# A change to a kernel

A Trainium2 kernel in raw Bass. Each change is traced through the code before it is run; then its result is given, and at the end why.

## The inputs

The reference program's inputs, by name, type and shape:

~~~text
x: float32 [8, 1024, 512]
condB_zX: float32 [8]
condB_zY: float32 [8]
condB_zR: float32 [8]
itok_B_0_2: int32 [8]
itok_B_0_7: int32 [8]
itok_B_0_6: int32 [8]
L1_cond_W1: float32 [512, 128]
L1_cond_b1: float32 [128]
L1_cond_v: float32 [128]
L2_cond_weight: float32 [8, 512, 512]
L2_cond_bias: float32 [8, 512]
L3_cond_down_w: float32 [8, 512, 128]
L3_cond_down_b: float32 [8, 128]
L3_cond_up_w: float32 [8, 128, 512]
L3_cond_up_b: float32 [8, 512]
L3_cond_ln_g: float32 [8, 512]
L3_cond_ln_b: float32 [8, 512]
~~~

## The kernel

This version passes the check below. Parts that the changes do not touch are left out, as marked.

~~~python
from contextlib import ExitStack
import numpy as np
import concourse.bass as bass
from concourse import mybir
F32 = mybir.dt.float32
F32R = mybir.dt.float32r
I32 = mybir.dt.int32
ALU = mybir.AluOpType
ACT = mybir.ActivationFunctionType
AX = mybir.AxisListType
P = 128
BIG = -1.0e30
EPS = 1e-5
TABLE = 7
Z_X, Z_Y, CENTRE, MINUS_R, IS_PREFIX, IS_POSTFIX, IS_CLOZE = range(7)
def wait_past(eng, sem, count):
    if isinstance(count, int) and count <= 0:
        return
    eng.wait_ge(sem, count)
class Chain:
    def __init__(self, sem, per_batch):
        self.sem, self.per_batch, self.n = sem, per_batch, 0
    def start(self):
        assert self.n in (0, self.per_batch)
# ... lines 25 to 28 left out
    def wait(self, eng, batch):
        eng.wait_ge(self.sem, batch * self.per_batch + self.n)
def build(nc, x, condB_zX, condB_zY, condB_zR, itok_B_0_2, itok_B_0_7, itok_B_0_6,
          L1_W1, L1_b1, L1_v, L2_w, L2_b, L3_dw, L3_db, L3_uw, L3_ub, L3_g, L3_b, out):
    B, S, D = x.shape
# ... lines 34 to 36 left out
    NC = NJ // 2
# ... lines 38 to 43 left out
    with ExitStack() as ctx:
# ... lines 45 to 57 left out
        raw3 = sb("raw3", [P, 3, B])
        iota_i = sb("iota_i", [P, NJ], I32)
        tok_i = sb("tok_i", [P, B], I32)
        tok_f = sb("tok_f", [P, B])
        table = sb("table", [P, TABLE, B])
        xn = sb("xn", [P, NC, 2, D + 2])
        xu = sb("xu", [P, NC, 2, D])
        xd = sb("xd", [P, 2, 2, D])
        cur = sb("cur", [P, TABLE])
# ... lines 67 to 152 left out
        cur_ready = sem("cur_ready")
# ... lines 154 to 157 left out
        c_done = sem("c_done")
# ... lines 159 to 216 left out
        dve_opening = sem("dve_opening")
# ... lines 218 to 221 left out
        x_loaded = [sem(f"x_loaded{c}") for c in range(NC)]
        below_added = [sem(f"below_added{c}") for c in range(NC)]
        base_stored = [sem(f"base_stored{i}") for i in range(XB)]
        stored = [sem(f"stored{i}") for i in range(OB)]
        CREDIT = NJ
        LAST, FIRST_LAST = B - 1, 2
        SEEDED = (3, 4, 5, 6)
        CONST_DMAS, SCALAR_DMAS, CONST_MADE = 3, 4, 3
        X_DMAS = [5] + [2] * (NC - 1)
        BELOW_DMAS = [1] * (NC - 1) + [4]
        def before(t, ring):
            return t - ring if t >= ring else max(u for u in range(NJ) if u % ring == t % ring) - NJ
        def half(h):
# ... lines 235 to 240 stand in the diff
            for i in range(B - 2):
                program(i, i + 1, i + 2, 1 - i % 2)
            program(B - 2, B - 1, None, 1)
            program(B - 1, None, None, 0)
        block = ctx.enter_context(nc.Block())
        @block.sync
        def _(sp):
            def col(a):
                return a.rearrange("(p o) -> p o", o=1)
            def spread(a):
                return a.rearrange("(o b) -> o b", o=1).to_broadcast([P, B])
            def load_scalars():
                for q, z in enumerate((condB_zX, condB_zY, condB_zR)):
# ... lines 254 to 268 left out
            def load_x(n, c):
                r0, size = c * 2 * P, 2 * P
                wait_past(sp, l0_done, NC * (n - 1) + c + 1)
# ... lines 272 to 289 left out
            def load_rows(n):
# ... lines 291 to 300 left out
            def load_linear(n):
                subject = token(itok_B_0_7, n, NSUB)
                profile = token(itok_B_0_6, n, NPROF)
                wait_past(sp, wt_ps, 3 * n)
                wait_past(sp, bz_ps, n)
                sp.dma_start(wn[:, :, :], L2_w[bass.ds(subject, 1), :, :].rearrange(
                    "s (k p) h -> p (s k) h", p=P)).then_inc(wt_loaded, 16)
                sp.dma_start(wd[:, :, :], L3_dw[bass.ds(profile, 1), :, :].rearrange(
                    "s (k p) h -> p (s k) h", p=P)).then_inc(wt_loaded, 16)
                sp.dma_start(b_col[:, :], L2_b[bass.ds(subject, 1), :].rearrange(
                    "s (k p) -> p (s k)", p=P), allow_slow_non_contiguous=True).then_inc(wt_loaded, 16)
                wait_past(sp, bz_ready, n)
                sp.dma_start(bd_col[:, :], L3_db[bass.ds(profile, 1), :].rearrange("s p -> p s")
                             ).then_inc(wt_loaded, 16)
            def load_scale(n, q):
                profile = token(itok_B_0_6, n, NPROF)
# ... lines 317 to 328 stand in the diff
            load_first(1)
            load_first(2)
            load_first(3)
            load_constants()
            load_linear(0)
            sp.wait_ge(rows_summed, 1)
            load_rows(0)
            load_scale(0, 0)
# ... lines 337 to 347 stand in the diff
            def link(ins):
                own[0] += 1
                ins.then_inc(pool_own, 1)
                pool.wait_ge(pool_own, own[0])
            def diagonals():
                link(pool.memset(strip, 0.0))
                pool.affine_select(out=strip, in_=strip, compare_op=ALU.not_equal, fill=1.0, base=1,
                                   pattern=[[-1, P + 2]], channel_multiplier=1).then_inc(strip_made, 1)
                link(pool.memset(ends, 0.0))
                link(pool.affine_select(out=ends, in_=ends, compare_op=ALU.not_equal, fill=1.0, base=0,
                                        pattern=[[-1, NJ], [S, P]], channel_multiplier=1))
                pool.affine_select(out=ends, in_=ends, compare_op=ALU.not_equal, fill=1.0,
                                   base=-NJ - S * (P - 1), pattern=[[-1, NJ], [S, P]],
# ... lines 361 to 382 left out
            def add_below(m, c):
# ... lines 384 to 392 left out
                if c == NC - 1:
# ... lines 394 to 399 left out
            def left_and_right(m, c):
                pool.wait_ge(halo, NC * m + c + 1)
                wait_past(pool, l0_done, NC * m + c - 1)
                pool.tensor_tensor(xd[:, c % 2, :, :], xn[:, c, :, 0:D], xn[:, c, :, 2:D + 2],
                                   ALU.add).then_inc(pool_a, 1)
# ... lines 405 to 409 left out
            def bias_rest(n, q):
# ... lines 411 to 416 left out
            def root(b, t):
                r = t % OB
                pool.wait_ge(ve_ready, NJ * b + t + 1)
                pool.tensor_tensor(rstd[:, r:r + 1], ve[:, r:r + 1], minus_half[:, :],
                                   ALU.pow).then_inc(rstd_ready, 1)
            def finish(b, t):
                pool.wait_ge(scaled, NJ * b + t + 1)
                pool.wait_ge(base_stored[t % XB], 16 * (NJ // XB * b + t // XB) + 32)
                pool.dma_start(out[bass.ds(b, 1), blk(t), :].rearrange("b p d -> p (b d)"),
                               o_sb[:, t % OB, :], accum_op=ALU.add).then_inc(stored[t % OB], 16)
            def rest_up(n, q):
                pool.wait_ge(wuh_ready, n + 1)
                pool.tensor_tensor(wul[:, q, :], wu[:, :], wuh[:, q, :].bitcast(F32),
                                   ALU.subtract).then_inc(wul_ready, 1)
            def rest_x2(n, q, k):
                pool.wait_ge(x2h_ready, KD * n + k + 1)
# ... lines 433 to 438 stand in the diff
                    finish(b, 0)
                    root(b, 2)
                    finish(b, 1)
                    for t in range(3, NJ):
                        root(b, t)
                    return
                if n is None and b is None:
                    for c in range(NC):
                        first_left_and_right(c)
                    constants()
# ... lines 449 to 503 stand in the diff
            diagonals()
            run(pool, program)
        @block.tensor
        def _(pe):
            mm = pe.matmul
            def split_product(dst, parts, first, last):
                for q, (lhs, rhs) in enumerate(parts):
                    ins = mm(dst, lhs, rhs, start=first and q == 0, stop=last and q == len(parts) - 1,
                             skip_group_check=True)
                return ins
            def transpose_x1(n, q, c):
                pe.wait_ge(l0_done, NC * n + c + 1)
                wait_past(pe, *((wtl_ready, 3 * n - 2), (wtl_ready, 3 * n), (x1t_ready, NC * n + 1),
                                (x1t_ready, NC * n + 2))[c])
# ... lines 518 to 533 left out
            def score_hidden(n, q, h):
                pe.wait_ge(x1t_ready, NC * n + 2 * h + 2)
# ... lines 536 to 542 left out
            def spread_scores(n, h):
                pe.wait_ge(th_ready, 2 * n + h + 1)
                pe.wait_ge(x1t_ready, NC * n + 3)
# ... lines 546 to 765 left out
        def _(act):
            def copy(dst, src):
                return act.activation(dst, src, ACT.Identity)
            def reflect(m, c):
                act.wait_ge(x_loaded[c], 16 * X_DMAS[c] * m + 16)
                copy(xn[:, c, :, 0:D + 2:D + 1], xn[:, c, :, 2:D:D - 3]).then_inc(halo, 1)
            def scale_rows(m, c):
                act.wait_ge(cur_ready, m + 1)
                act.wait_ge(below_added[c], 16 * BELOW_DMAS[c] * m)
                act.activation(xu[:, c, :, :], xu[:, c, :, :], ACT.Identity,
                               scale=cur[:, Z_Y:Z_Y + 1]).then_inc(scaled_rows, 1)
            def scale_sides(c):
                act.wait_ge(pool_a, c + 1)
                act.activation(xu[:, c, :, :], xd[:, c % 2, :, :], ACT.Identity,
                               scale=cur[:, Z_X:Z_X + 1]).then_inc(scaled_rows, 1)
            def first_centre(c):
                act.wait_ge(cur_ready, 1)
                wait_past(act, l0_done, c - 1)
                act.activation(own0[:, c % 2, :, :], xn[:, c, :, 1:D + 1], ACT.Identity,
                               bias=cur[:, CENTRE:CENTRE + 1], scale=cur[:, MINUS_R:MINUS_R + 1]
                               ).then_inc(c_done, 1)
            def centre(m, c):
                act.wait_ge(around, NC * (m - 1) + c + 1)
                act.activation(xd[:, c % 2, :, :], xn[:, c, :, 1:D + 1], ACT.Identity,
                               bias=cur[:, CENTRE:CENTRE + 1], scale=cur[:, MINUS_R:MINUS_R + 1]
                               ).then_inc(c_done, 1)
            def keep_x1t(n, q, c):
                act.wait_ge(xt_ps, NC * n + c + 1)
                wait_past(act, y_ps, NJ * (n - 2) + 2 * c + 2)
                pair = (pair_b, pair_a)[c % 2]
                copy(x1t[q][:, :, c * 2 * P:(c + 1) * 2 * P],
                     pair[:, :].rearrange("p (k q) -> p k q", k=KD)).then_inc(x1t_ready, 1)
            def hidden(n, h):
                wait_past(act, p_mm, KD * n)
                act.wait_ge(h_ps, 2 * n + h + 1)
                act.activation(th[:, half(h)], hidden_ps[h], ACT.Tanh,
                               bias=b1_col[:, 0:1]).then_inc(th_ready, 1)
            def small_exps(n):
                act.wait_ge(arg_ready, n + 1)
                wait_past(act, g_ps, n)
                act.activation(EX, ARG, ACT.Exp).then_inc(ex_ready, 1)
            def row_exps(n):
                act.wait_ge(negm_ready, n + 1)
                for j in range(NJ):
                    ins = act.activation(pn[:, blk(j)], pn[:, blk(j)], ACT.Exp, bias=NEGM[:, j:j + 1],
                                         accum_out=ZD[:, j:j + 1])
                ins.then_inc(p_exp, 1)
            def round_v(n):
                act.wait_ge(v_ps, n + 1)
                wait_past(act, z_ps, 2 * n)
                copy(vh[:, :, :], pair_a[:, 0:KD * P].rearrange("p (k q) -> p k q", k=KD)
                     ).then_inc(vh_ready, 1)
            def round_w(n, part):
                lo, hi = W_PARTS[part][0], W_PARTS[part][-1] + 1
                act.wait_ge(wt_ps, 3 * n + part + 1)
                wait_past(act, y_ps, NJ * n)
                copy(wth[:, lo:hi, :], w_ps[part].rearrange("p (k q) -> p k q", k=hi - lo)
                     ).then_inc(wth_ready, 1)
            def round_up(n, q):
                act.wait_ge(up_loaded, 16 * n + 16)
                wait_past(act, y_free, NJ * (n - 1) + CREDIT)
                copy(wuh[:, q, :], wu[:, :]).then_inc(wuh_ready, 1)
            def round_bias(n, q):
                act.wait_ge(row_loaded, 96 * n + 96)
                wait_past(act, y_free, NJ * (n - 1) + CREDIT)
                copy(bias[:, q, :], rows[:, :]).then_inc(bias_h, 1)
            def keep_p(n, h):
                act.wait_ge(pt_ps, 2 * n + h + 1)
                if h == 0:
                    copy(pt[:, :, P], E_ROW)
                copy(pt[:, 4 * h:4 * h + 4, 0:P], pair_a[:, half(h)].rearrange("p (j l) -> p j l", l=P)
                     ).then_inc(pt_ready, 1)
            def keep_alpha(n):
                act.wait_ge(al_ps, n + 1)
                wait_past(act, x2s, KD * NG * n)
                copy(alb[:, :], pair_b[:, :]).then_inc(alb_ready, 1)
            def round_x2(n, q, k):
                act.wait_ge(x2s, NG * (KD * n + k + 1))
                copy(x2h[q][:, k, :], x2f[:, k % 2, :]).then_inc(x2h_ready, 1)
            def adapter_relu(n, h):
# ... lines 846 to 852 left out
            def keep_bias(n):
                act.wait_ge(bias_ps, n + 1)
                copy(bias_all[:, :], ys[2][:, :]).then_inc(bias_kept, 1)
            def seed(b, t):
                act.wait_ge(y_free, NJ * b + before(t, YB) + 1 + CREDIT)
                copy(ys[t % YB][:, :], bias_all[:, :]).then_inc(y_seeded, 1)
            def keep_x3(b, t):
                act.wait_ge(y_ps, NJ * b + t + 1)
                act.wait_ge(base_stored[t % XB], 16 * (NJ // XB * b + t // XB) + 16)
                copy(x3[:, t % XB, :], ys[t % YB][:, :]).then_inc(x3_ready, 1)
            def scale(b, t):
                o = o_sb[:, t % OB, :]
                act.wait_ge(rstd_ready, NJ * b + t + 1)
                act.wait_ge(y_free, NJ * b + t + 1 + CREDIT)
                act.activation(o, o, ACT.Identity, scale=rstd[:, t % OB:t % OB + 1]).then_inc(scaled, 1)
            def store_base(b, t):
                act.wait_ge(x3_ready, NJ * b + t + 1)
                act.dma_start(out[bass.ds(b, 1), blk(t), :].rearrange("b p d -> p (b d)"),
                              x3[:, t % XB, :]).then_inc(base_stored[t % XB], 16)
            def keep_last_x3(t):
                act.wait_ge(y_ps, NJ * LAST + t + 1)
                if t - XB >= FIRST_LAST:
                    act.wait_ge(last_sum, t - XB - FIRST_LAST + 1)
                else:
                    act.wait_ge(base_stored[t % XB], 16 * (NJ // XB * LAST + t // XB) + 16)
                copy(x3[:, t % XB, :], ys[t % YB][:, :]).then_inc(x3_ready, 1)
            def store_last(t):
# ... lines 880 to 885 stand in the diff
                    seed(b, 4)
                    keep_last_x3(3)
                    scale(b, 1)
                    seed(b, 5)
                    keep_last_x3(4)
                    seed(b, 6)
                    store_last(2)
                    for t in range(5, NJ):
                        keep_last_x3(t)
                        store_last(t - 2)
                    store_last(NJ - 2)
                    store_last(NJ - 1)
                    return
                if n is None and b is None:
                    reflect(m, 0)
                    first_centre(0)
                    reflect(m, 1)
                    scale_sides(0)
                    first_centre(1)
                    reflect(m, 2)
                    scale_sides(1)
                    reflect(m, 3)
                    first_centre(2)
                    scale_sides(2)
                    keep_x1t(m, 1 - q, 0)
                    scale_sides(3)
                    first_centre(3)
                    keep_x1t(m, 1 - q, 1)
                    keep_x1t(m, 1 - q, 2)
                    hidden(m, 0)
                    keep_x1t(m, 1 - q, 3)
                    round_up(m, 1 - q)
# ... lines 918 to 1015 stand in the diff
            for q in range(OB):
                direct = len([t for t in range(FIRST_LAST, NJ) if t % OB == q])
                act.wait_ge(stored[q], 16 * (B * NJ // OB - direct) + 16)
                act.wait_ge(last_stored[q], 16 * direct)
        @block.vector
        def _(dve):
            opening = Chain(dve_opening, 3)
            front = Chain(dve_front, 21)
            back = Chain(dve_back, NJ)
            def by_j(a):
                return a.rearrange("p (a b) -> p a b", b=NJ)
            def make_table():
                made = [0]
# ... lines 1029 to 1044 left out
                zx, zy, zr = (raw3[:, q, :] for q in range(3))
                link(dve.tensor_copy(tok_f[:, :], tok_i[:, :]))
                link(dve.tensor_copy(table[:, Z_X:Z_Y + 1, :], raw3[:, 0:2, :]))
                link(dve.tensor_scalar(table[:, MINUS_R, :], zr, -1.0, None, ALU.mult))
                link(dve.tensor_scalar(table[:, IS_PREFIX, :], tok_f[:, :], 0.0, None, ALU.is_equal))
                link(dve.tensor_scalar(table[:, IS_POSTFIX, :], tok_f[:, :], 1.0, None, ALU.is_equal))
                centre, cloze = table[:, CENTRE, :], table[:, IS_CLOZE, :]
                link(dve.tensor_scalar(centre, zx, -2.0, 1.0, ALU.mult, ALU.add))
                link(dve.scalar_tensor_tensor(out=centre, in0=zy, scalar=-2.0, in1=centre,
                                              op0=ALU.mult, op1=ALU.add))
                link(dve.tensor_tensor(centre, centre, zr, ALU.add))
                link(dve.tensor_scalar(cloze, table[:, IS_PREFIX, :], -1.0, 1.0, ALU.mult, ALU.add))
                dve.tensor_tensor(cloze, cloze, table[:, IS_POSTFIX, :], ALU.subtract).then_inc(table_made, 1)
                dve.wait_ge(table_made, 1)
# ... lines 1059 to 1064 stand in the diff
            def take_mask(n):
                opening.mark(dve.tensor_scalar(mask[:, :], masks[:, 2, :], cur[:, IS_CLOZE:IS_CLOZE + 1],
                                             None, ALU.mult))
                for kind, col in ((1, IS_POSTFIX), (0, IS_PREFIX)):
                    opening.wait(dve, n)
                    opening.mark(dve.scalar_tensor_tensor(
                        out=mask[:, :], in0=masks[:, kind, :], scalar=cur[:, col:col + 1],
                        in1=mask[:, :], op0=ALU.mult, op1=ALU.add))
            def add_around(m, c):
                dve.wait_ge(scaled_rows, NC * m + c + 1)
                dve.wait_ge(pool_a, NC * m + c + 1)
                dve.scalar_tensor_tensor(out=xu[:, c, :, :], in0=xd[:, c % 2, :, :], scalar=cur[:, Z_X:Z_X + 1],
                                         in1=xu[:, c, :, :], op0=ALU.mult, op1=ALU.add
                                         ).then_inc(around, 1)
# ... lines 1079 to 1097 left out
            def times_x(m, c):
                dve.wait_ge(c_done, NC * m + c + 1)
                dve.tensor_tensor(xd[:, c % 2, :, :], xd[:, c % 2, :, :], xn[:, c, :, 1:D + 1],
                                  ALU.mult).then_inc(own_done, 1)
            def diffuse(m, q, c):
                dve.wait_ge(own_done, NC * m + c + 1)
# ... lines 1104 to 1108 left out
            def add_identity(n):
# ... lines 1110 to 1115 left out
            def mask_scores(n, h):
                if h == 0:
                    dve.wait_ge(dve_opening, opening.per_batch * n + opening.per_batch)
# ... lines 1119 to 1127 left out
            def maxima(n):
# ... lines 1129 to 1146 left out
            def rest_v(n):
                dve.wait_ge(vh_ready, n + 1)
                dve.tensor_tensor(vl[:, :, :], pair_a[:, 0:KD * P].rearrange("p (k q) -> p k q", k=KD),
                                  vh[:, :, :].bitcast(F32), ALU.subtract).then_inc(vl_ready, 1)
            def block_weights(n):
# ... lines 1152 to 1157 left out
            def row_weights(n):
# ... lines 1159 to 1170 left out
            def probabilities(n, h):
# ... lines 1172 to 1176 left out
            def adapter_bias(n):
                dve.wait_ge(bz_ps, n + 1)
                wait_past(dve, zf_ready, 4 * n)
                dve.tensor_tensor(bz[:, :], BZ, bd_col[:, :], ALU.add).then_inc(bz_ready, 1)
            def rest_w(n, part):
                lo, hi = W_PARTS[part][0], W_PARTS[part][-1] + 1
                dve.wait_ge(wth_ready, 3 * n + part + 1)
                dve.tensor_tensor(wtl[:, lo:hi, :], w_ps[part].rearrange("p (k q) -> p k q", k=hi - lo),
                                  wth[:, lo:hi, :].bitcast(F32), ALU.subtract).then_inc(wtl_ready, 1)
            def carry_products(n, k):
# ... lines 1187 to 1195 left out
            def carry_sums(n, k):
                front.wait(dve, n)
                front.mark(dve.tensor_reduce(carry(k), prod[:, k % 2, :, :], AX.X, ALU.add))
            def add_carry(n, k, g):
# ... lines 1200 to 1213 left out
            def rest_z(n, h):
                dve.wait_ge(zf_ready, 4 * n + 2 * h + 2)
                dve.tensor_tensor(zl[:, half(h)], zf[:, half(h)], zh[:, half(h)].bitcast(F32),
                                  ALU.subtract).then_inc(zl_ready, 1)
            def moments(b, t):
# ... lines 1219 to 1227 left out
                if isinstance(b, int) and b == LAST and t - OB >= FIRST_LAST:
                    dve.wait_ge(last_stored[t % OB], 16)
                else:
                    dve.wait_ge(stored[t % OB], 16 * (NJ // OB * b + t // OB) + 16)
                dve.tensor_scalar(ve[:, r:r + 1], mv[:, r, 1:2], EPS, None, ALU.add).then_inc(ve_ready, 1)
            def subtract_mean(b, q, t):
                dve.wait_ge(g_loaded, 16 * b + 16)
                dve.scalar_tensor_tensor(out=o_sb[:, t % OB, :], in0=ys[t % YB][:, :],
                                         scalar=mv[:, t % OB, 0:1], in1=g_row[:, q, :],
                                         op0=ALU.subtract, op1=ALU.mult).then_inc(y_free, 1)
            def sum_last(t):
                dve.wait_ge(rstd_ready, NJ * LAST + t + 1)
                dve.wait_ge(x3_ready, NJ * LAST + t + 1)
                dve.wait_ge(y_free, NJ * LAST + t + 1 + CREDIT)
# ... lines 1242 to 1247 stand in the diff
                    subtract_mean(b, 1 - q, 1)
                    for t in range(2, NJ):
                        moments(b, t)
                        subtract_mean(b, 1 - q, t)
                        sum_last(t)
                    return
                if n is None and b is None:
                    take_scalars(m)
                    for c in range(NC):
                        first_times_x(c)
                        add_rows(c)
                        first_diffuse(1 - q, c)
                    dve.wait_ge(const_made, CONST_MADE)
                    take_mask(m)
                    add_identity(m)
# ... lines 1263 to 1364 stand in the diff
            for slot in range(XB):
                dve.sem_inc(base_stored[slot], 16)
            make_table()
            run(dve, program)
_INS = ["x", "condB_zX", "condB_zY", "condB_zR", "itok_B_0_2", "itok_B_0_7", "itok_B_0_6",
        "L1_cond_W1", "L1_cond_b1", "L1_cond_v", "L2_cond_weight", "L2_cond_bias", "L3_cond_down_w",
        "L3_cond_down_b", "L3_cond_up_w", "L3_cond_up_b", "L3_cond_ln_g", "L3_cond_ln_b"]
def kernel(**inputs):
    import concourse.bacc as bacc
    from concourse.bass_utils import run_bass_kernel_spmd
    nc = bacc.Bacc("TRN2", target_bir_lowering=False, num_devices=1)
    arrays, args = {}, []
    for name in _INS:
# ... lines 1378 to 1384 left out
~~~

## The check

Each version is built for the chip and then run in the instruction-level simulator with its race detector on. The run must end, and the outputs must be finite and agree with the reference within bounds. A version can fail by a data race, a semaphore race, a deadlock, NaN or inf, wrong values, a read of memory that it has not written, or a refusal by the build. The simulator fills memory that was never written with NaN and refuses most reads of bytes that still belong to an earlier tile.

## Change 1, to the kernel above

~~~diff
--- before.py
+++ after.py
@@ -235,6 +235,8 @@
             return slice(h * HALF, (h + 1) * HALF)
         def blk(j):
             return slice(j * P, (j + 1) * P)
+        def following(m):
+            return m + 1 if m is not None and m + 1 < B else None
         def run(eng, program):
             program(None, None, 0, 1)
             program(None, 0, 1, 0)
@@ -317,12 +319,6 @@
                 wait_past(sp, y_free, NJ * (n - 1) + CREDIT)
                 sp.dma_start(g_row[:, q, :], L3_g[bass.ds(profile, 1), :].to_broadcast([P, D])
                              ).then_inc(g_loaded, 16)
-            def load(n, q):
-                load_rows(n)
-                load_linear(n)
-                load_scale(n, q)
-                for c in range(NC):
-                    load_x(n + 1, c)
             load_scalars()
             load_first(0)
             load_edges()
@@ -337,11 +333,26 @@
             for c in range(NC):
                 sp.wait_ge(rows_summed, 2 * c + 2)
                 load_x(1, c)
-            for n in range(1, B - 1):
-                load(n, n % 2)
-            load_rows(B - 1)
-            load_linear(B - 1)
-            load_scale(B - 1, 1)
+            load_rows(1)
+            load_x(2, 0)
+            load_linear(1)
+            load_x(2, 1)
+            load_scale(1, 1)
+            load_x(2, 2)
+            load_x(2, 3)
+            load_x(3, 0)
+            for n in range(2, B):
+                if n + 1 < B:
+                    load_x(n + 1, 1)
+                load_rows(n)
+                if n + 1 < B:
+                    load_x(n + 1, 2)
+                load_linear(n)
+                load_scale(n, n % 2)
+                if n + 1 < B:
+                    load_x(n + 1, 3)
+                if n + 2 < B:
+                    load_x(n + 2, 0)
         @block.gpsimd
         def _(pool):
             own = [0]
@@ -433,6 +444,21 @@
                 pool.wait_ge(x2s, NG * (KD * n + k + 1))
                 pool.tensor_tensor(x2l[q][:, k, :], x2f[:, k % 2, :], x2h[q][:, k, :].bitcast(F32),
                                    ALU.subtract).then_inc(x2l_ready, 1)
+            def second_program(n, m, q):
+                add_below(m, 0)
+                add_below(m, 1)
+                add_below(m, 2)
+                add_below(m, 3)
+                left_and_right(m, 0)
+                left_and_right(m, 1)
+                rest_x2(n, q, 0)
+                rest_x2(n, q, 1)
+                rest_up(n, q)
+                bias_rest(n, q)
+                rest_x2(n, q, 2)
+                rest_x2(n, q, 3)
+                left_and_right(m, 2)
+                left_and_right(m, 3)
             def program(b, n, m, q):
                 if n is None and m is None:
                     root(b, 1)
@@ -449,55 +475,49 @@
                     pool.wait_ge(rows_summed, NJ)
                     open_slots()
                     return
-                if b is not None:
-                    root(b, 1)
-                if m is not None:
-                    add_below(m, 0)
-                    add_below(m, 1)
+                e = following(m)
+                if b is None:
+                    second_program(n, m, q)
+                    add_below(e, 0)
+                    left_and_right(e, 0)
+                    add_below(e, 1)
+                    left_and_right(e, 1)
+                    root(n, 0)
+                    return
+                root(b, 1)
+                if m is not None:
                     add_below(m, 2)
                     add_below(m, 3)
-                if b is not None:
-                    finish(b, 0)
-                    root(b, 2)
-                if m is not None:
-                    left_and_right(m, 0)
-                if b is not None:
-                    finish(b, 1)
-                    root(b, 3)
-                if m is not None:
-                    left_and_right(m, 1)
-                if n is not None:
-                    rest_x2(n, q, 0)
-                if b is not None:
-                    root(b, 4)
-                if n is not None:
-                    rest_x2(n, q, 1)
-                    rest_up(n, q)
-                    bias_rest(n, q)
-                if b is not None:
-                    finish(b, 2)
-                if n is not None:
-                    rest_x2(n, q, 2)
-                if b is not None:
-                    finish(b, 3)
-                if n is not None:
-                    rest_x2(n, q, 3)
-                if b is not None:
-                    finish(b, 4)
-                    root(b, 5)
+                finish(b, 0)
+                root(b, 2)
+                finish(b, 1)
+                root(b, 3)
                 if m is not None:
                     left_and_right(m, 2)
-                if b is not None:
-                    root(b, 6)
+                rest_x2(n, q, 0)
+                root(b, 4)
+                rest_x2(n, q, 1)
+                rest_up(n, q)
+                bias_rest(n, q)
+                finish(b, 2)
+                rest_x2(n, q, 2)
+                finish(b, 3)
+                rest_x2(n, q, 3)
+                finish(b, 4)
+                root(b, 5)
                 if m is not None:
                     left_and_right(m, 3)
-                if b is not None:
-                    root(b, 7)
-                    finish(b, 5)
-                    finish(b, 6)
-                    finish(b, 7)
-                if n is not None:
-                    root(n, 0)
+                root(b, 6)
+                root(b, 7)
+                finish(b, 5)
+                finish(b, 6)
+                finish(b, 7)
+                if e is not None:
+                    add_below(e, 0)
+                    left_and_right(e, 0)
+                    add_below(e, 1)
+                    left_and_right(e, 1)
+                root(n, 0)
             def open_slots():
                 for slot in range(OB):
                     pool.dma_start(o_sb[0:1, slot, :], L3_g[0:1, :]).then_inc(stored[slot], 16)
@@ -880,6 +900,53 @@
                 act.wait_ge(last_sum, t - FIRST_LAST + 1)
                 act.dma_start(out[LAST:LAST + 1, blk(t), :].rearrange("b p d -> p (b d)"),
                               o_sb[:, t % OB, :]).then_inc(last_stored[t % OB], 16)
+            def second_program(n, m, e, q):
+                small_exps(n)
+                row_exps(n)
+                round_v(n)
+                reflect(m, 0)
+                reflect(m, 1)
+                reflect(m, 2)
+                reflect(m, 3)
+                keep_p(n, 0)
+                keep_p(n, 1)
+                keep_alpha(n)
+                scale_rows(m, 0)
+                centre(m, 0)
+                round_x2(n, q, 0)
+                round_x2(n, q, 1)
+                scale_rows(m, 1)
+                round_x2(n, q, 2)
+                round_x2(n, q, 3)
+                round_w(n, 0)
+                round_w(n, 1)
+                centre(m, 1)
+                scale_rows(m, 2)
+                adapter_relu(n, 0)
+                adapter_relu(n, 1)
+                round_w(n, 2)
+                keep_x1t(m, 1 - q, 0)
+                scale_rows(m, 3)
+                centre(m, 2)
+                keep_x1t(m, 1 - q, 1)
+                keep_bias(n)
+                keep_x3(n, 0)
+                store_base(n, 0)
+                centre(m, 3)
+                keep_x3(n, 1)
+                store_base(n, 1)
+                keep_x1t(m, 1 - q, 2)
+                hidden(m, 0)
+                reflect(e, 0)
+                reflect(e, 1)
+                scale_rows(e, 0)
+                keep_x1t(m, 1 - q, 3)
+                centre(e, 0)
+                round_up(m, 1 - q)
+                hidden(m, 1)
+                scale(n, 0)
+                seed(n, 3)
+                round_bias(m, 1 - q)
             def program(b, n, m, q):
                 if n is None and m is None:
                     keep_last_x3(2)
@@ -918,98 +985,87 @@
                     hidden(m, 1)
                     round_bias(m, 1 - q)
                     return
-                if n is not None:
-                    small_exps(n)
-                    row_exps(n)
-                    round_v(n)
-                if b is not None:
-                    keep_x3(b, 2)
-                    store_base(b, 2)
-                    keep_x3(b, 3)
-                    store_base(b, 3)
-                    seed(b, 4)
-                    scale(b, 1)
-                if m is not None:
-                    reflect(m, 0)
-                    reflect(m, 1)
+                e = following(m)
+                if b is None:
+                    second_program(n, m, e, q)
+                    return
+                small_exps(n)
+                row_exps(n)
+                round_v(n)
+                keep_x3(b, 2)
+                store_base(b, 2)
+                if m is not None:
+                    scale_rows(m, 1)
+                keep_x3(b, 3)
+                store_base(b, 3)
+                seed(b, 4)
+                scale(b, 1)
+                if m is not None:
+                    centre(m, 1)
+                keep_p(n, 0)
+                keep_p(n, 1)
+                keep_alpha(n)
+                if m is not None:
                     reflect(m, 2)
                     reflect(m, 3)
-                if n is not None:
-                    keep_p(n, 0)
-                    keep_p(n, 1)
-                    keep_alpha(n)
-                if m is not None:
-                    scale_rows(m, 0)
-                if b is not None:
-                    keep_x3(b, 4)
-                    store_base(b, 4)
-                    seed(b, 5)
-                if m is not None:
-                    centre(m, 0)
-                if n is not None:
-                    round_x2(n, q, 0)
-                if b is not None:
-                    scale(b, 2)
-                if n is not None:
-                    round_x2(n, q, 1)
-                if m is not None:
-                    scale_rows(m, 1)
-                if b is not None:
-                    seed(b, 6)
-                    scale(b, 3)
-                    keep_x3(b, 5)
-                    store_base(b, 5)
-                if n is not None:
-                    round_x2(n, q, 2)
-                if b is not None:
-                    scale(b, 4)
-                    keep_x3(b, 6)
-                    store_base(b, 6)
-                if n is not None:
-                    round_x2(n, q, 3)
-                if b is not None:
-                    keep_x3(b, 7)
-                    store_base(b, 7)
-                if n is not None:
-                    round_w(n, 0)
-                    round_w(n, 1)
-                if m is not None:
-                    centre(m, 1)
+                keep_x3(b, 4)
+                store_base(b, 4)
+                seed(b, 5)
+                round_x2(n, q, 0)
+                scale(b, 2)
+                round_x2(n, q, 1)
+                scale(b, 3)
+                seed(b, 6)
+                keep_x3(b, 5)
+                store_base(b, 5)
+                round_x2(n, q, 2)
+                scale(b, 4)
+                keep_x3(b, 6)
+                store_base(b, 6)
+                if m is not None:
                     scale_rows(m, 2)
-                if n is not None:
-                    adapter_relu(n, 0)
-                    adapter_relu(n, 1)
-                if n is not None:
-                    round_w(n, 2)
+                round_x2(n, q, 3)
+                keep_x3(b, 7)
+                store_base(b, 7)
+                round_w(n, 0)
+                round_w(n, 1)
+                if m is not None:
+                    centre(m, 2)
+                adapter_relu(n, 0)
+                adapter_relu(n, 1)
+                round_w(n, 2)
                 if m is not None:
                     keep_x1t(m, 1 - q, 0)
-                if b is not None:
-                    scale(b, 5)
+                scale(b, 5)
                 if m is not None:
                     scale_rows(m, 3)
-                    centre(m, 2)
                     keep_x1t(m, 1 - q, 1)
-                if b is not None:
-                    scale(b, 6)
-                    scale(b, 7)
-                if n is not None:
-                    keep_bias(n)
-                    keep_x3(n, 0)
-                    store_base(n, 0)
+                scale(b, 6)
+                scale(b, 7)
+                keep_bias(n)
+                keep_x3(n, 0)
+                store_base(n, 0)
                 if m is not None:
                     centre(m, 3)
-                if n is not None:
-                    keep_x3(n, 1)
-                    store_base(n, 1)
+                keep_x3(n, 1)
+                store_base(n, 1)
+                if e is not None:
+                    reflect(e, 0)
+                    reflect(e, 1)
                 if m is not None:
                     keep_x1t(m, 1 - q, 2)
                     hidden(m, 0)
+                if e is not None:
+                    scale_rows(e, 0)
+                if m is not None:
                     keep_x1t(m, 1 - q, 3)
+                if e is not None:
+                    centre(e, 0)
+                if m is not None:
                     round_up(m, 1 - q)
                     hidden(m, 1)
-                if n is not None:
-                    scale(n, 0)
-                    seed(n, 3)
+                scale(n, 0)
+                seed(n, 3)
                 if m is not None:
                     round_bias(m, 1 - q)
             run(act, program)
@@ -1059,6 +1115,7 @@
             def take_scalars(n):
                 opening.start()
                 wait_past(dve, c_done, NC * n)
+                wait_past(dve, dve_opening, opening.per_batch * n)
                 dve.tensor_copy(cur[:, :], table[:, :, bass.ds(n, 1)].rearrange("p a b -> p (a b)")
                                 ).then_inc(cur_ready, 1)
                 dve.wait_ge(cur_ready, n + 1)
@@ -1242,6 +1299,62 @@
                 o = o_sb[:, t % OB, :]
                 dve.scalar_tensor_tensor(out=o, in0=o, scalar=rstd[:, t % OB:t % OB + 1], in1=x3[:, t % XB, :],
                                          op0=ALU.mult, op1=ALU.add).then_inc(last_sum, 1)
+            def second_program(n, m, e, q):
+                maxima(n)
+                block_weights(n)
+                row_weights(n)
+                probabilities(n, 0)
+                rest_v(n)
+                adapter_bias(n)
+                probabilities(n, 1)
+                take_scalars(m)
+                carry_products(n, 0)
+                carry_sums(n, 0)
+                add_around(m, 0)
+                add_carry(n, 0, 2)
+                add_carry(n, 0, 0)
+                add_carry(n, 0, 1)
+                carry_products(n, 1)
+                carry_sums(n, 1)
+                add_carry(n, 1, 2)
+                add_carry(n, 1, 0)
+                carry_products(n, 2)
+                add_carry(n, 1, 1)
+                carry_sums(n, 2)
+                add_carry(n, 2, 2)
+                times_x(m, 0)
+                carry_products(n, 3)
+                add_carry(n, 2, 0)
+                carry_sums(n, 3)
+                add_carry(n, 2, 1)
+                add_carry(n, 3, 2)
+                add_carry(n, 3, 0)
+                add_carry(n, 3, 1)
+                diffuse(m, 1 - q, 0)
+                add_around(m, 1)
+                rest_w(n, 0)
+                rest_w(n, 1)
+                times_x(m, 1)
+                diffuse(m, 1 - q, 1)
+                rest_w(n, 2)
+                add_around(m, 2)
+                times_x(m, 2)
+                diffuse(m, 1 - q, 2)
+                rest_z(n, 0)
+                add_around(m, 3)
+                rest_z(n, 1)
+                times_x(m, 3)
+                diffuse(m, 1 - q, 3)
+                take_mask(m)
+                moments(n, 0)
+                take_scalars(e)
+                subtract_mean(n, q, 0)
+                add_around(e, 0)
+                add_identity(m)
+                times_x(e, 0)
+                diffuse(e, q, 0)
+                mask_scores(m, 0)
+                mask_scores(m, 1)
             def program(b, n, m, q):
                 if n is None and m is None:
                     moments(b, 1)
@@ -1263,102 +1376,85 @@
                     mask_scores(m, 0)
                     mask_scores(m, 1)
                     return
-                if n is not None:
-                    maxima(n)
-                if b is not None:
-                    moments(b, 1)
-                if n is not None:
-                    block_weights(n)
-                if b is not None:
-                    subtract_mean(b, 1 - q, 1)
-                if n is not None:
-                    row_weights(n)
-                    probabilities(n, 0)
-                    rest_v(n)
-                    adapter_bias(n)
-                    probabilities(n, 1)
-                if m is not None:
-                    take_scalars(m)
-                if b is not None:
-                    moments(b, 2)
-                    moments(b, 3)
-                if n is not None:
-                    carry_products(n, 0)
-                if b is not None:
-                    subtract_mean(b, 1 - q, 2)
-                if n is not None:
-                    carry_sums(n, 0)
-                if m is not None:
-                    add_around(m, 0)
-                if n is not None:
-                    add_carry(n, 0, 2)
-                    add_carry(n, 0, 0)
-                    add_carry(n, 0, 1)
-                    carry_products(n, 1)
-                    carry_sums(n, 1)
-                    add_carry(n, 1, 2)
-                    add_carry(n, 1, 0)
-                if b is not None:
-                    subtract_mean(b, 1 - q, 3)
-                if n is not None:
-                    carry_products(n, 2)
-                    add_carry(n, 1, 1)
-                    carry_sums(n, 2)
-                if b is not None:
-                    moments(b, 4)
-                if n is not None:
-                    add_carry(n, 2, 2)
-                if b is not None:
-                    subtract_mean(b, 1 - q, 4)
-                if m is not None:
-                    times_x(m, 0)
-                if n is not None:
-                    carry_products(n, 3)
-                    add_carry(n, 2, 0)
-                    carry_sums(n, 3)
-                    add_carry(n, 2, 1)
-                    add_carry(n, 3, 2)
-                    add_carry(n, 3, 0)
-                    add_carry(n, 3, 1)
-                if m is not None:
-                    diffuse(m, 1 - q, 0)
+                e = following(m)
+                if b is None:
+                    second_program(n, m, e, q)
+                    return
+                maxima(n)
+                moments(b, 1)
+                block_weights(n)
+                subtract_mean(b, 1 - q, 1)
+                row_weights(n)
+                probabilities(n, 0)
+                rest_v(n)
+                adapter_bias(n)
+                probabilities(n, 1)
+                if m is not None:
                     add_around(m, 1)
-                if b is not None:
-                    moments(b, 5)
-                    subtract_mean(b, 1 - q, 5)
-                if n is not None:
-                    rest_w(n, 0)
-                    rest_w(n, 1)
-                if b is not None:
-                    moments(b, 6)
-                    subtract_mean(b, 1 - q, 6)
+                moments(b, 2)
+                moments(b, 3)
                 if m is not None:
                     times_x(m, 1)
+                carry_products(n, 0)
+                subtract_mean(b, 1 - q, 2)
+                carry_sums(n, 0)
+                add_carry(n, 0, 2)
+                add_carry(n, 0, 0)
+                add_carry(n, 0, 1)
+                carry_products(n, 1)
+                carry_sums(n, 1)
+                if m is not None:
                     diffuse(m, 1 - q, 1)
-                if n is not None:
-                    rest_w(n, 2)
-                if b is not None:
-                    moments(b, 7)
-                    subtract_mean(b, 1 - q, 7)
+                add_carry(n, 1, 2)
+                add_carry(n, 1, 0)
+                subtract_mean(b, 1 - q, 3)
+                carry_products(n, 2)
+                add_carry(n, 1, 1)
+                carry_sums(n, 2)
+                moments(b, 4)
+                add_carry(n, 2, 2)
+                subtract_mean(b, 1 - q, 4)
+                carry_products(n, 3)
+                add_carry(n, 2, 0)
+                carry_sums(n, 3)
+                add_carry(n, 2, 1)
+                add_carry(n, 3, 2)
+                add_carry(n, 3, 0)
+                add_carry(n, 3, 1)
                 if m is not None:
                     add_around(m, 2)
+                moments(b, 5)
+                subtract_mean(b, 1 - q, 5)
+                rest_w(n, 0)
+                rest_w(n, 1)
+                moments(b, 6)
+                subtract_mean(b, 1 - q, 6)
+                if m is not None:
                     times_x(m, 2)
                     diffuse(m, 1 - q, 2)
-                if n is not None:
-                    rest_z(n, 0)
+                rest_w(n, 2)
+                moments(b, 7)
+                subtract_mean(b, 1 - q, 7)
+                rest_z(n, 0)
                 if m is not None:
                     add_around(m, 3)
-                if n is not None:
-                    rest_z(n, 1)
+                rest_z(n, 1)
                 if m is not None:
                     times_x(m, 3)
                     diffuse(m, 1 - q, 3)
                     take_mask(m)
-                if n is not None:
-                    moments(n, 0)
-                    subtract_mean(n, q, 0)
+                moments(n, 0)
+                if e is not None:
+                    take_scalars(e)
+                subtract_mean(n, q, 0)
+                if e is not None:
+                    add_around(e, 0)
                 if m is not None:
                     add_identity(m)
+                if e is not None:
+                    times_x(e, 0)
+                    diffuse(e, q, 0)
+                if m is not None:
                     mask_scores(m, 0)
                     mask_scores(m, 1)
             dve.sem_inc(y_free, CREDIT)
~~~

### Trace

1. The diff by hunk.
- `following(m)` gives `e = m + 1`, or None at the end.
- SP: `load` is removed. `load_x(n + 2, 0)` moves a program earlier and is interleaved with `load_rows`, `load_linear` and `load_scale`. This touches `xn`, `xu`, `x_loaded` and `l0_done`.
- Pool: `second_program` is new, and `add_below(e, 0/1)` and `left_and_right(e, 0/1)` end each program. This touches `xu`, `xd`, `halo`, `pool_a` and `below_added`.
- ACT: `reflect(e, 0/1)`, `scale_rows(e, 0)` and `centre(e, 0)` move a program earlier. `scale_rows(m, 1)` and `centre(m, 1)` move to the top.
- DVE: `take_scalars` gains a wait on `dve_opening`. `take_scalars(e)`, `add_around(e, 0)`, `times_x(e, 0)` and `diffuse(e, q, 0)` move a program earlier. This touches `cur`, `xu`, `xd` and `x1`.
- No shapes, operands or allocations change.

2. Numbers. NJ = 8 and NC = 4. The programs are P0 = (None, None, 0), P1 = (None, 0, 1) with e = 2, P2 = (0, 1, 2) with e = 3, and so on. `program(B - 3, B - 2, B - 1)` has e = None. On every engine, chunks 0 to 3 of each batch are still issued once and in ascending order. The counts `NC * m + c + 1` on `halo`, `pool_a`, `c_done` and `l0_done`, and `NC * (m - 1) + c + 1` on `around`, keep their meaning.

3. Is `cur` overwritten while it is still read? Take `take_scalars(2)` in P1.
- The ACT readers end with `centre(1, 3)`, the 8th `c_done` increment, and `wait_past(dve, c_done, NC * n)` asks for 8.
- `scale_rows(1, 3)` precedes `add_around(1, 3)` through `scaled_rows`, and `centre(1, 3)` waits on `around`.
- The DVE readers in `take_mask(1)` make marks 4 to 6, and the new wait asks for `dve_opening >= 6`. That wait closes the question.
- `opening.start()` finds `n == 3`, because `take_mask(m)` precedes it.
- `add_identity` and `mask_scores` now run after `cur` changes. Their bodies are left out.

4. Does SP close a cycle in P1? `load_x(2, c)` waits `l0_done >= 5 + c`, which is `diffuse(1, c)`.
- `load_x(2, 0)` stands before `load_linear(1)`, which PE needs late in P1.
- `load_linear(1)` waits `wt_ps >= 3` and `bz_ready >= 1`. Both come from batch 0 work in P1 that needs no batch-2 load.
- ACT `reflect(2, 1)` needs `load_x(2, 1)`, so it needs `diffuse(1, 1)` and `load_linear(1)`, both earlier in P1.
- `round_up(1)` and `round_bias(1)` need `load_rows(1)`, which is first on SP. Its own waits are left out.
- No printed wait points forward here.

5. Does SP close a cycle in a middle trip? For n = 2 the order is `load_x(3, 1)`, `load_rows(2)`, `load_x(3, 2)`, `load_linear(2)`, `load_scale(2, 0)`, `load_x(3, 3)`, `load_x(4, 0)`.
- `load_x(3, 0)` waits `l0_done >= 9`, which is `diffuse(2, 0)` at the end of P1.
- `load_x(3, 1)` waits for 10, which is `diffuse(2, 1)` early in P2. That needs `scale_rows(2, 1)`, Pool `left_and_right(2, 1)` and `centre(2, 1)`.
- `load_scale(2, 0)` waits `y_free >= 16`, which is `subtract_mean(0, 7)` in P2.
- The consumers `reflect(3, 2)` and `reflect(3, 3)` sit in P3, later than all of these.

6. Does Pool's tail block `root(n, 0)`? In P1, `left_and_right(2, 1)` waits `halo >= 10` and `l0_done >= 8`.
- `reflect(2, 1)` follows `hidden(1, 0)` on ACT. That needs `keep_x1t(1, ·, 1)` and PE, and no Pool work after `left_and_right(1, 3)`.
- `root(0, 0)` is needed by ACT `scale(0, 0)`, which stands after both reflects.
- DVE `add_around(2, 0)` needs `pool_a >= 9` and `scaled_rows >= 9`. `scale_rows(2, 0)` needs `cur_ready >= 3` from the earlier `take_scalars(2)`.
- `keep_x1t(1, ·, 3)` needs `diffuse(1, 3)`, which is already issued.
- `centre(2, 0)` waits `around >= 5`, and `times_x(2, 0)` waits `c_done >= 9`. The chain runs forward.

7. Does the top of P2 cycle between ACT and DVE?
- ACT `keep_x3(0, 2)` needs PE's `y_ps >= 3`.
- `scale(0, 1)` needs `root(0, 1)` and `subtract_mean(0, 1)`, both ahead of `add_around(2, 1)`.
- `seed(0, 4)` waits `y_free >= before(4, YB) + 9`. YB is left out. With a ring of 3, `before` is 1, giving 10, met by `subtract_mean(0, 1)`.
- `centre(2, 1)` waits `around >= 6`, which is `add_around(2, 1)`. That follows `probabilities(1, 1)`, which needs `row_exps(1)`, earlier on ACT.
- `centre(2, 1)` now stands before `keep_p(1, ·)`. The DVE work before `add_around(2, 1)` includes `rest_v`, on `round_v`, and `adapter_bias`, on `bz_ps`. PE's order is left out.
- `moments(0, 2)` and `moments(0, 3)` precede `times_x(2, 1)` and need `u_ps` up to 4. ACT's `keep_x3(0, 3)`, which waits `y_ps >= 4`, stands before `keep_p`.

8. Does Pool's middle stretch cycle? `left_and_right(2, 2)` moves ahead of `rest_x2(1, q, 0)` and waits `halo >= 11` and `l0_done >= 9`.
- `reflect(2, 2)` follows `keep_alpha(1)` and needs `load_x(2, 2)`, which waits only on P1 work.
- Before that point ACT needs from Pool only `root(0, 1)`.
- `add_below(2, 2)` and `add_below(2, 3)` stand before `finish(0, 0)`. Their waits are left out, and their loads depend on P1 alone.
- `add_around(2, 2)` needs `scale_rows(2, 2)`, which follows `scale(0, 4)`. That needs `moments(0, 4)`, `subtract_mean(0, 4)` and `root(0, 4)`. All precede `add_around(2, 2)`.
- `keep_x3(0, 6)` also precedes `scale_rows(2, 2)` on ACT, while DVE's `moments(0, 5)` follows `add_around(2, 2)`. `y_ps >= 7` needs `seed(0, 6)`, which waits for block 3 to be freed, and `subtract_mean(0, 3)` comes earlier.
- `keep_x3(0, 7)` follows `scale_rows(2, 2)`, so block 7 is not on that path.

9. Is the `xd` ring safe? `left_and_right(2, 0)` writes slot 0 after `l0_done >= 7`, which is `diffuse(1, 2)`, the last user. `left_and_right(2, 1)` writes slot 1 after `l0_done >= 8`. `centre` overwrites its slot only after `around`.

10. Is `xn` safe? `load_x(3, 0)` waits for `diffuse(2, 0)`, which follows `times_x(2, 0)`, `centre(2, 0)` and `left_and_right(2, 0)`. Any row reads that cross chunks are in lines left out.

11. Can a semaphore wait be met by the wrong increments?
- `reflect(m, c)` waits `16 * X_DMAS[c] * m + 16`. The next batch's load on that semaphore is gated by `diffuse(m, c)`, which depends on that reflect through `halo`.
- The Trainium skill, "DMA: Bandwidth & Descriptors", warns that DMAs in flight on one semaphore can fill each other's count. The `l0_done` gate keeps batches apart.
- `below_added[c]` for batch m + 1 follows `load_x`, so it follows `scale_rows(m, c)`.

12. Is the parity buffer written by `diffuse(e, q, 0)` free? Slot q belonged to batch n = e − 2. Its readers are PE's `transpose_x1(n, q, c)` in the previous program and possibly batch-n work in this one. The body of `diffuse` and PE's program are left out. In DVE order the call follows `moments(n, 0)`, which depends on PE's block 0 of batch n.

13. The last trips. With e = None the early calls drop, and batch B − 1 chunk 0 was done a program before. SP's n = B − 1 issues only rows, linear and `load_scale(B - 1, 1)`. The final programs are unchanged.

14. Weighing. The printed waits show no cycle, and no overwrite in the printed lines is left unordered. The riskiest new access is the early rewrite of `cur` after `take_mask(m)`, closed by `wait_past(dve, dve_opening, opening.per_batch * n)`. What remains open lies in omitted lines: the early `diffuse(e, q, 0)` write and PE's order against the moved `centre(m, 1)`. The forecast is a pass.

Verdict before the run: it passes the check (chance of passing: 62 in 100).

### Result

The version passed the check.

## Why change 1 passed

A near version failed with a data race:

~~~text
RaceCondition: Single-core race (core 0)
WRITE(cur) without proper synchronization with prior op READ(cur) which is DVE instruction #144, but this WRITE is only synchronized with DVE instructions through #143.
Prior Instruction I-6366 : DVE TensorScalarPtr wait:S[dve_opening]>=5 out=[dt.float32@mask_set:[[200, 128], [1, 200]]] in=[dt.float32@masks_set:[[600, 128], [1, 200]], dt.float32@cur_set+4:[[7, 128], [1, 1]], dt.float32@mask_set:[[200, 128], [1, 200]]] op0=AluOpType.mult reverse0=False op1=AluOpType.add reverse1=False apply_transpose=False is_tensor_scalar_addr=False is_scalar_tensor_tensor=True is_tensor_tensor_scan=False negate_second_output=False  update:S[dve_opening]++1
[cut]
~~~

From that version to this one:

~~~diff
--- before.py
+++ after.py
@@ -1116,4 +1116,5 @@
                 opening.start()
                 wait_past(dve, c_done, NC * n)
+                wait_past(dve, dve_opening, opening.per_batch * n)
                 dve.tensor_copy(cur[:, :], table[:, :, bass.ds(n, 1)].rearrange("p a b -> p (a b)")
                                 ).then_inc(cur_ready, 1)
@@ -1346,6 +1347,6 @@
                 diffuse(m, 1 - q, 3)
                 take_mask(m)
+                moments(n, 0)
                 take_scalars(e)
-                moments(n, 0)
                 subtract_mean(n, q, 0)
                 add_around(e, 0)
@@ -1443,7 +1444,7 @@
                     diffuse(m, 1 - q, 3)
                     take_mask(m)
+                moments(n, 0)
                 if e is not None:
                     take_scalars(e)
-                moments(n, 0)
                 subtract_mean(n, q, 0)
                 if e is not None:
~~~

The most exposed place is the rewrite of `cur` in `take_scalars(e)`. In the kernel before the change `take_scalars(m)` stood in the next program, behind `mask_scores`, whose `dve.wait_ge(dve_opening, opening.per_batch * n + opening.per_batch)` already covered all three reads of `take_mask`. The change moves the copy ahead of `mask_scores`, so that cover is lost.

The near version's message names the reader: I-6366, a `scalar_tensor_tensor` into `mask` with `wait:S[dve_opening]>=5`, reading `cur_set+4`. Column 4 is `IS_PREFIX`, so this is the last instruction of `take_mask(1)`, which makes increment 6. The writer is cut from the message. The only printed write to `cur` is the `tensor_copy` of `take_scalars`, and in the near version `take_scalars(2)` follows `take_mask(1)` directly. It was synchronized through #143 only, which fits the wait for 5, while the reader is #144.

The message points to the deciding rule: a DVE write needs a wait or an explicit drain that covers an earlier instruction's read of the same bytes, even on that one engine. The added `wait_past(dve, dve_opening, opening.per_batch * n)` asks for 3 × 2 = 6, which only that last read supplies. `moments(n, 0)` was also moved between the two. Neither the wait without that move nor the move without the wait was run, and most of the body of `moments` is left out, so the run does not show whether the move alone would also have ordered the pair.

The Trainium skill, "VectorE: DVE Perf Modes", measures stale same-engine reads after writes. It does not say what an unguarded write after a read does. The simulator pass settles nothing about the chip.

The trace in hindsight. The forecast was right. Step 3 decided it: marks 4 to 6 of `take_mask(1)` against the new wait for 6, the pair that the near version's message points to. Step 13 is false in saying that the final programs are unchanged: `program(B - 2, B - 1, None, 1)` runs the rewritten body, where ACT now issues `scale(b, 3)` before `seed(b, 6)`. Step 8's claim that ACT needs only `root(0, 1)` from Pool holds only for Pool's P2 work, since `centre(2, 1)` depends through `around` on `left_and_right(2, 1)` from the end of P1. Neither point changed the result.

Step 7 guessed a ring of 3 for `YB`. Steps 4, 8, 10 and 12 rested on left-out lines: the waits of `load_rows` and `add_below`, the body of `diffuse`, and PE's program. The result settles, for the simulator, the doubts left open: the early `diffuse(e, q, 0)` write, PE's order against the moved `centre(m, 1)`, and `add_identity` and `mask_scores` running after `cur` changes.

To carry over. When a change moves the rewrite of a per-batch scalar tile such as `cur` earlier in a raw Bass program, list every reader of the old value, those on the writer's own engine included. Check that a wait or an explicit drain before the write covers the last of these reads on each engine, since the wait that used to cover it may now stand after the write.
